# A change to a kernel

A Trainium2 kernel in raw Bass. Each change is traced through the code before it is run; then its result is given, and at the end why.

## The inputs

From the reference program:

~~~python
kernel_name = 'mk_gnn_ffn_d1_gnn_r8_eab8f3'
~~~

The reference program's inputs, by name, type and shape:

~~~text
x: float32 [12500, 256]
src: int32 [212500]
dst: int32 [212500]
L0_gnn_W1: float32 [256, 256]
L0_gnn_att_src1: float32 [1, 4, 64]
L0_gnn_att_dst1: float32 [1, 4, 64]
L0_gnn_b1: float32 [256]
L0_gnn_W2: float32 [256, 256]
L0_gnn_att_src2: float32 [1, 4, 64]
L0_gnn_att_dst2: float32 [1, 4, 64]
L0_gnn_b2: float32 [256]
L0_ffn_Wr: float32 [256, 8]
L0_ffn_br: float32 [8]
L0_ffn_W1: float32 [8, 256, 512]
L0_ffn_b1: float32 [8, 512]
L0_ffn_W2: float32 [8, 512, 256]
L0_ffn_b2: float32 [8, 256]
L0_ffn_gamma: float32 [256]
L0_ffn_beta: float32 [256]
~~~

## The kernel

This version passes the check below. Parts that the changes do not touch are left out, as marked.

~~~python
from contextlib import ExitStack
import concourse.bass as bass
from concourse import mybir
ALU = mybir.AluOpType
ACT = mybir.ActivationFunctionType
AX = mybir.AxisListType
F32 = mybir.dt.float32
BF16 = mybir.dt.bfloat16
I32 = mybir.dt.int32
P = 128
NBLK = 125
T = 18
CAP = P * T
HEADS = 4
STG = 4
GRP = 4
BIG = 1.0e30
SLOPE = 0.2
# ... lines 19 to 21 left out
class Chain:
# ... lines 23 to 25 left out
    def link(self, ins):
        self.n += 1
        ins.then_inc(self.sem, 1)
        self.eng.wait_ge(self.sem, self.base + self.n)
    def steps(self, total, first, last, body):
        pairs = (total - first - last) // 2
        assert first % 2 == 0 and first >= 2 and pairs * 2 == total - first - last
        for b in range(first):
            before = self.n
            body(b, b // 2, b % 2)
            per = self.n - before
        start = self.n
        if pairs:
            with self.eng.Fori(0, pairs) as i:
                for u in range(2):
                    self.base, self.n = i * (2 * per) + (start + u * per), 0
                    body(i * 2 + (first + u), i + first // 2, u)
                    assert self.n == per, (self.n, per)
        self.base, self.n = 0, start + per * 2 * pairs
        for b in range(total - last, total):
            body(b, b // 2, b % 2)
def build(nc, x, src, dst, W1, as1, ad1, b1, W2, as2, ad2, b2, Wr, br, fW1, fb1, fW2, fb2, gamma, beta, out):
    N, D = x.shape
    E, = src.shape
    C = D // HEADS
    KT = D // P
    NX, F = Wr.shape[1], fW1.shape[2]
    FT = F // P
    NB = N // NBLK
    NG = NB // GRP
    HW = D + HEADS
    HWX = D + 2 * HEADS
    GW = D + 2 * HEADS + 1
# ... lines 59 to 76 left out
    with ExitStack() as ctx:
        def sb(name, shape, dt=F32):
            return ctx.enter_context(nc.sbuf_tensor(name, shape, dt))
        def sem(name):
            return ctx.enter_context(nc.semaphore(name))
        bank = {n: ctx.enter_context(nc.psum_tensor(n, [P, 512], F32)) for n in
                ("p_acc", "p_st0", "p_st1", "p_expand", "p_rows", "p_xt", "p_h", "p_small")}
        p_acc, p_expand, p_rows, p_xt, p_h, p_small = (bank[n] for n in ("p_acc", "p_expand", "p_rows", "p_xt", "p_h", "p_small"))
        p_st = [bank["p_st0"], bank["p_st1"]]
        ident = sb("ident", [P, P])
# ... lines 87 to 90 left out
        bias = [sb("bias1", [NBLK, D]), sb("bias2", [NBLK, D])]
# ... lines 92 to 97 left out
        G = [sb(f"G{q}", [P, T, GW]) for q in range(2)]
# ... lines 99 to 110 left out
        xg = [sb(f"xg{q}", [NBLK, GRP, D]) for q in range(2)]
        xng = [sb(f"xng{q}", [NBLK, GRP, D]) for q in range(2)]
        stats = sb("stats", [NBLK, GRP, 6])
        mv = sb("mv", [NBLK, GRP, 2])
        rs = sb("rs", [NBLK, 6, GRP])
        rs_i = sb("rs_i", [NBLK, 2, GRP], I32)
# ... lines 117 to 132 stand in the diff
        run_end = [sb(f"run_end{q}", [P, T]) for q in range(2)]
        penF = [sb(f"penF{q}", [P, HEADS, T + 1]) for q in range(2)]
        penB = [sb(f"penB{q}", [P, HEADS, T + 1]) for q in range(2)]
        whole = [sb(f"whole{q}", [P, 2, HEADS]) for q in range(2)]
        vF = sb("vF", [P, HEADS, T + 1])
        vB = sb("vB", [P, HEADS, T + 1])
        rF = sb("rF", [P, HEADS, T + 1])
        rB = sb("rB", [P, HEADS, T + 1])
# ... lines 141 to 147 stand in the diff
        self_s = sb("self_s", [NBLK, 8, HEADS])
        hs = sb("hs", [NBLK, D])
        num = sb("num", [NBLK, D])
        h1 = sb("h1", [NBLK, D])
        hT = [sb(f"hT{q}", [P, KT, NBLK]) for q in range(2)]
        x1 = [sb(f"x1{q}", [NBLK, D]) for q in range(2)]
        xn2 = [sb(f"xn2{q}", [NBLK, D]) for q in range(2)]
        colsum = sb("colsum", [P, KT, NB])
        mean = sb("mean", [P, KT])
        wr_sb = sb("wr_sb", [P, KT, NX])
# ... lines 158 to 173 left out
            "s_dst", "s_dstf", "s_pad", "s_sampd", "s_sampb", "s_idx", "s_swin", "s_st", "s_stT", "s_starts"))
        x_ok = [sem(f"x_ok{q}") for q in range(2)]
        x_norm, xt_done, xt_copied, h_done, h_copied = (sem(n) for n in ("x_norm", "xt_done", "xt_copied", "h_done", "h_copied"))
        tab_st = [sem(f"tab_st{q}") for q in range(2)]
# ... lines 178 to 184 stand in the diff
                d[n] = [sem(f"{n}_l{l}_{q}") for q in range(2)]
            L.append(d)
        r_mean, r_logit, r_exp, r_sel, r_w, r_wb, r_load, r_ready, r_in, r_exp2, r_exp3, r_arg, r_arg2, r_arg3 = (sem(n) for n in (
# ... lines 188 to 197 left out
        def rsqrt(ch, eps_var, n, r, ri):
            v, y, t = r[:, 1, 0:n], r[:, 0, 0:n], r[:, 2, 0:n]
            vec = nc.vector
            ch.link(vec.tensor_scalar(v, eps_var, LN_EPS, None, ALU.add))
            ch.link(vec.tensor_scalar(ri[:, 0, 0:n], v.bitcast(I32), 1, None, ALU.logical_shift_right))
            ch.link(vec.tensor_scalar(y.bitcast(I32), ri[:, 0, 0:n], -1.0, RSQRT_MAGIC, ALU.mult, ALU.add))
            for _ in range(3):
                ch.link(vec.tensor_tensor(t, y, y, ALU.mult))
                ch.link(vec.tensor_tensor(t, t, v, ALU.mult))
                ch.link(vec.tensor_scalar(t, t, -0.5, 1.5, ALU.mult, ALU.add))
                ch.link(vec.tensor_tensor(y, y, t, ALU.mult))
        block = ctx.enter_context(nc.Block())
        @block.sync
        def _(sp):
            ch = Chain(sp, None)
# ... lines 213 to 231 left out
            def table_group(g, half, q):
                sp.wait_ge(h_copied, g * GRP + GRP)
                sp.dma_start(tabrows[0][:, bass.ds(g * GRP, GRP), :], hout[q][:, :, 0:HW]).then_inc(tab_st[q], 16)
                if not isinstance(g, int) or g < NG - 2:
                    sp.wait_ge(x_norm, g + 1)
                    sp.dma_start(xg[q][:], xrows[:, bass.ds(g * GRP + 2 * GRP, GRP), :]).then_inc(x_ok[q], 16)
            ch.steps(NG, 2, 3, table_group)
            sp.wait_ge(tab_st[0], 16 * ((NG + 1) // 2))
            sp.wait_ge(tab_st[1], 16 * (NG // 2))
            sp.wait_ge(s_starts, 1)
            sp.wait_ge(s_pad, 48)
            for l in range(2):
                s = L[l]
                def load_edges(b, q, s=s):
                    at = sp.value_load(starts_i[0:1, bass.ds(b, 1)], min_val=0, max_val=E - CAP)
                    sp.dma_start(src_w[q][:], src[bass.ds(at, CAP)].rearrange("(p k) -> p k", p=P)).then_inc(s["src_ok"][q], 16)
                    window = dpad[bass.ds(at, CAP)]
                    sp.dma_start(dst_w[q][:], bass.AP(window.tensor, window.offset, [[T, P], [1, T + 2]])).then_inc(s["dst_ok"][q], 16)
                def load_nodes(b, q, s=s, l=l):
                    sp.dma_start(hself[q][:], tabrows[l][:, bass.ds(b, 1), :].rearrange("p b d -> p (b d)")).then_inc(s["self_ok"][q], 16)
                    if l == 1:
# ... lines 253 to 265 stand in the diff
                                     hout[q][:, 0, 0:HW]).then_inc(s["stored"][q], 16)
                    else:
                        sp.wait_ge(s["feat_ok"], b + 1)
                        sp.dma_start(x1rows[:, bass.ds(b, 1), :].rearrange("p b d -> p (b d)"), x1[q][:]).then_inc(s["stored"][q], 16)
# ... lines 270 to 285 stand in the diff
                sp.dma_start(eW1[:, k, :, :], fW1[bass.ds(e, 1), :, :].rearrange("e (t p) f -> p (e t) f", p=P)).then_inc(r_load, 16)
                sp.dma_start(eW2[:, k, :, :], fW2[bass.ds(e, 1), :, :].rearrange("e (t p) n -> p (e t) n", p=P)).then_inc(r_load, 16)
                with nc.allow_non_contiguous_dma(reason="a bias by partition"):
                    sp.dma_start(eb1[:, k, :], fb1[bass.ds(e, 1), :].rearrange("e (t p) -> p (e t)", p=P)).then_inc(r_load, 16)
                sp.dma_start(eb2[:, k, :], fb2[bass.ds(e, 1), :]).then_inc(r_load, 16)
            def load_chunk(g, q):
                sp.dma_start(fxT[q][:], xT_d.rearrange("t p n -> p t n")[:, :, bass.ds(g * CHUNK, CHUNK)]).then_inc(f_ok[q], 16)
                sp.dma_start(xng[q][:], xnrows[:, bass.ds(g * GRP, GRP), :]).then_inc(f_ok[q], 16)
                sp.dma_start(fx1[q][:], x1rows[:, bass.ds(g * GRP, GRP), :]).then_inc(f_ok[q], 16)
            for g in range(2):
                load_chunk(g, g)
            def ffn_chunk(g, half, q):
                sp.wait_ge(f_done, g + 1)
                sp.dma_start(outrows[:, bass.ds(g * GRP, GRP), :], xg[q][:]).then_inc(f_st[q], 16)
# ... lines 300 to 303 left out
            sp.wait_ge(f_st[0], 16 * ((NG + 1) // 2))
            sp.wait_ge(f_st[1], 16 * (NG // 2))
        @block.gpsimd
        def _(pool):
            ch = Chain(pool, None)
# ... lines 309 to 320 left out
            for l in range(2):
# ... lines 322 to 328 left out
                def gather(b, half, q, s=s, l=l):
# ... lines 330 to 335 left out
                    for t in range(T):
                        pool.indirect_dma_start(out=G[q][:, t, 0:HW], out_offset=None, in_=tables[l],
                                                in_offset=bass.IndirectOffsetOnAxis(ap=src_w[q][:, t:t + 1], axis=0),
                                                bounds_check=N - 1, oob_is_err=False).then_inc(s["gathered"][q], 16)
                ch.steps(NB, 2, 2, gather)
        @block.tensor
        def _(pe):
            ch = Chain(pe, None)
            pe.wait_ge(s_const, 6)
            pe.wait_ge(s_in, SETUP_LOADS)
            for l in range(2):
                if l == 1:
                    pe.wait_ge(s_wTc, 1)
                for i in range(KT):
                    for j in range(KT):
                        m = pe.transpose(p_xt[:, (j * KT + i) * P:(j * KT + i + 1) * P], wext[l][:, i, j * P:(j + 1) * P], ident[:])
# ... lines 352 to 354 left out
                for i in range(KT):
                    for j in range(KT):
                        m = pe.matmul(p_small[:, (l * KT + i) * 16:(l * KT + i) * 16 + 2 * HEADS], wT[:, j, i * P:(i + 1) * P], attm[:, l, j, :],
                                      start=(j == 0), stop=(j == KT - 1))
# ... lines 359 to 380 stand in the diff
            for l in range(2):
                s = L[l]
                pe.wait_ge(h_copied, NB)
                if l == 1:
                    pe.wait_ge(L[0]["hh_copied"], NB)
# ... lines 386 to 392 stand in the diff
                            pe.wait_ge(s["st_copied"], n - 1)
                        lo, hi = gi * STG, min(T, gi * STG + STG)
                        bankt = p_st[(gi + q * (NGROUPS_ST % 2)) % 2]
                        for t in range(lo, hi):
# ... lines 397 to 426 stand in the diff
                        pe.wait_ge(s["ft_copied"], b)
                    for t in range(KT):
                        m = pe.transpose(p_xt[:, t * P:t * P + NBLK], f[:, t * P:(t + 1) * P], ident[0:NBLK, 0:NBLK])
                    m.then_inc(s["ft_done"], 1)
                    if l == 0:
                        pe.wait_ge(s["ft_copied"], b + 1)
                        if not (isinstance(b, int) and b == 0):
                            pe.wait_ge(s["hh_copied"], b)
# ... lines 435 to 441 stand in the diff
                m = pe.matmul(p_small[0:1, 0:NX], mean[:, t:t + 1], wr_sb[:, t, :], start=(t == 0), stop=(t == KT - 1))
            m.then_inc(r_logit, 1)
            pe.wait_ge(r_w, 1)
            pe.matmul(p_small[:, 16:16 + TOP_K], ones[:, :], wsel[:, :], start=True, stop=True).then_inc(r_wb, 1)
            pe.wait_ge(r_ready, 1)
            hbank = [p_st[0], p_st[1], p_expand, p_rows]
            obank = [p_acc, p_xt, p_h, p_small]
            def ffn_chunk(g, half, q):
                pe.wait_ge(f_ok[q], half * 48 + 48)
# ... lines 451 to 459 left out
                for j in range(GRP):
                    if not (isinstance(g, int) and g == 0):
                        pe.wait_ge(f_read, g * GRP + (j + 1 - GRP))
# ... lines 463 to 469 left out
        def _(act):
            ch = Chain(act, act_s)
            for l in range(2):
# ... lines 473 to 475 left out
                nc.scalar.copy(wT[:].rearrange("p t n -> p (t n)"), p_xt[:, 0:KT * D]).then_inc(s_wTc, 1)
                act.wait_ge(s_watt, l + 1)
                for i in range(KT):
                    m = nc.scalar.copy(wext[l][:, i, D:HWX], p_small[:, (l * KT + i) * 16:(l * KT + i) * 16 + 2 * HEADS])
                    if i == KT - 1:
# ... lines 481 to 499 stand in the diff
                def pre(b, q, s=s):
                    for gi in range(NGROUPS_ST):
                        act.wait_ge(s["st_done"], b * NGROUPS_ST + gi + 1)
                        if gi == 0 and not (isinstance(b, int) and b == 0):
# ... lines 504 to 516 stand in the diff
                            act.wait_ge(s["hh_done"], b - 1)
                        else:
                            act.wait_ge(s["stored2"][q], half * 16)
                    elif l == 1:
                        act.wait_ge(L[0]["hh_done"], NB)
                    if l == 0:
                        nc.scalar.copy(hT[q][:], p_xt[:, 0:KT * P].rearrange("p (t n) -> p t n", t=KT)[:, :, 0:NBLK]).then_inc(s["ft_copied"], 1)
# ... lines 524 to 530 stand in the diff
                        nc.scalar.copy(hout[q][:, 0, :], p_h[0:NBLK, 0:HWX]).then_inc(s["hh_copied"], 1)
                    else:
                        for t in range(KT):
# ... lines 534 to 541 stand in the diff
            act.wait_ge(r_ready, 1)
            hbank = [p_st[0], p_st[1], p_expand, p_rows]
            def ffn_chunk(g, half, q):
                for n in range(TOP_K * FT):
                    c = g * (TOP_K * FT) + n
                    act.wait_ge(f_hid, c + 1)
                    if n == 0 and not (isinstance(g, int) and g < 2):
                        act.wait_ge(f_out, g * GRP - GRP)
                    nc.scalar.activation(hid[q][:, n, :], hbank[n % 4][:, 0:CHUNK], ACT.Gelu,
                                         bias=eb1[:, n // FT, n % FT:n % FT + 1]).then_inc(f_gelu, 1)
            ch.steps(NG, 2, 3, ffn_chunk)
        @block.vector
        def _(dve):
            vec = nc.vector
            ch = Chain(dve, dve_s)
# ... lines 557 to 581 left out
            def table_group(g, half, q):
                dve.wait_ge(x_ok[q], half * 16 + 16)
                for j in range(GRP):
                    link(vec.bn_stats(stats[:, j, :], xg[q][:, j, :]))
                    dve.sem_inc(wait_here, 1)
                    link(vec.bn_aggr(mv[:, j, :], stats[:, j, :]))
                rsqrt(ch, mv[:, :, 1], GRP, rs, rs_i)
                if not (isinstance(g, int) and g < 2):
                    dve.wait_ge(xt_done, g * GRP - GRP)
                for j in range(GRP):
                    m = vec.tensor_scalar(xng[q][:, j, :], xg[q][:, j, :], mv[:, j, 0:1], rs[:, 0, j:j + 1], ALU.subtract, ALU.mult)
                m.then_inc(x_norm, 1)
            ch.steps(NG, 2, 3, table_group)
            dve.wait_ge(s_stT, 1)
            vec.tensor_copy(starts_i[:], p_small[0:1, 128:128 + NB]).then_inc(s_starts, 1)
            for t_, col in ((vF, 0), (vB, T)):
                link(vec.memset(t_[:, :, col], -BIG))
            for q in range(2):
                link(vec.memset(penF[q][:, :, 0], -BIG))
                link(vec.memset(penB[q][:, :, T], -BIG))
            link(vec.memset(carF[:, 0:1], -BIG))
            link(vec.memset(carB[:, P:P + 1], -BIG))
            link(vec.memset(zeros[:], 0.0))
            for l in range(2):
                s = L[l]
                if l == 0:
                    dve.wait_ge(h_copied, NB)
# ... lines 609 to 737 stand in the diff
            dve.wait_ge(r_logit, 1)
            R = lambda i: rt[:, i, :]
            S = lambda i, k: rt[:, i, k:k + 1]
            link(vec.tensor_tensor(R(2), p_small[0:1, 0:NX], R(0), ALU.add))
            def softmax(dst_i_, src_i_, arg, done):
                link(vec.tensor_reduce(S(5, 0), R(src_i_), AX.X, ALU.max))
                vec.tensor_scalar(R(3), R(src_i_), S(5, 0), None, ALU.subtract).then_inc(arg, 1)
                dve.wait_ge(done, 1)
                link(vec.tensor_reduce(S(5, 1), R(4), AX.X, ALU.add))
# ... lines 747 to 815 left out
~~~

## The check

Each version is built for the chip and then run in the instruction-level simulator with its race detector on. The run must end, and the outputs must be finite and agree with the reference within bounds. A version can fail by a data race, a semaphore race, a deadlock, NaN or inf, wrong values, a read of memory that it has not written, or a refusal by the build. The simulator fills memory that was never written with NaN and refuses most reads of bytes that still belong to an earlier tile.

## Change 1, to the kernel above

~~~diff
--- before.py
+++ after.py
@@ -117,16 +117,13 @@
         xT = [sb(f"xT{q}", [P, KT, NBLK]) for q in range(2)]
         hout = [sb(f"hout{q}", [NBLK, GRP, HWX]) for q in range(2)]
         node = [sb("node1", [NBLK, NB, 2 * HEADS]), sb("node2", [NBLK, NB, 2 * HEADS])]
-        node_parts = sb("node_parts", [NBLK, NB, 3, 2 * HEADS], BF16)
-        node_rest = sb("node_rest", [NBLK, NB, 2 * HEADS])
         src_w = [sb(f"src_w{q}", [P, T], I32) for q in range(2)]
         dst_w = [sb(f"dst_w{q}", [P, T + 2]) for q in range(2)]
         hself = [sb(f"hself{q}", [NBLK, HW]) for q in range(2)]
         xres = [sb(f"xres{q}", [NBLK, D]) for q in range(2)]
         onehot = [sb(f"onehot{q}", [P, T, NBLK]) for q in range(2)]
-        onehotT = sb("onehotT", [NBLK, T, P], BF16)
+        onehotT = sb("onehotT", [NBLK, T, P])
         node_q = [sb(f"node_q{q}", [NBLK, 2 * HEADS]) for q in range(2)]
-        parts_q = [sb(f"parts_q{q}", [NBLK, 3 * 2 * HEADS], BF16) for q in range(2)]
         dloc = sb("dloc", [P, T])
         link_w = sb("link_w", [P, T + 1])
         pen = sb("pen", [P, T + 1])
@@ -141,7 +138,6 @@
         row_pen = sb("row_pen", [HEADS, 2, P])
         carF = sb("carF", [HEADS, P + 1])
         carB = sb("carB", [HEADS, P + 1])
-        expn = [sb(f"expn{q}", [P, T, 2 * HEADS]) for q in range(2)]
         runmax = sb("runmax", [P, T, HEADS])
         alpha = sb("alpha", [P, T, HEADS])
         logit = sb("logit", [P, T, HEADS])
@@ -178,7 +174,7 @@
         L = []
         for l in range(2):
             d = {n: sem(f"{n}_l{l}") for n in (
-                "parts", "onehot_ok", "st_done", "st_copied", "expand_done", "expand_read", "whole_ok", "ends_ok", "rows_done",
+                "onehot_done", "sum_ok", "onehot_ok", "st_done", "st_copied", "expand_done", "expand_read", "whole_ok", "ends_ok", "rows_done",
                 "carry_ok", "back_done", "logit_ok", "exp_ok", "prod_ok", "main_done", "acc_read", "sarg_ok", "sexp_ok",
                 "feat_ok", "ft_done", "ft_copied", "hh_done", "hh_copied", "epi_done")}
             for n in ("src_ok", "dst_ok", "self_ok", "xres_ok", "gathered", "stored", "stored2"):
@@ -253,13 +249,9 @@
                         sp.dma_start(xres[q][:], xrows[:, bass.ds(b, 1), :].rearrange("p b d -> p (b d)")).then_inc(s["xres_ok"][q], 16)
                 for b in range(2):
                     load_edges(b, b)
+                for b in range(2):
                     load_nodes(b, b)
-                def agg_block(b, half, q, s=s, l=l):
-                    last = isinstance(b, int) and b >= NB - 2
-                    if not last:
-                        sp.wait_ge(s["gathered"][q], (half + 1) * (16 * T))
-                        sp.wait_ge(s["onehot_ok"], b + 1)
-                        load_edges(b + 2, q)
+                def store_block(b, q, s=s, l=l):
                     if l == 0:
                         sp.wait_ge(s["hh_copied"], b + 1)
                         sp.dma_start(tabrows[1][:, bass.ds(b, 1), :].rearrange("p b d -> p (b d)"),
@@ -270,16 +262,22 @@
                         sp.dma_start(xnrows[:, bass.ds(b, 1), :].rearrange("p b d -> p (b d)"), xn2[q][:]).then_inc(s["stored"][q], 16)
                         sp.wait_ge(s["ft_copied"], b + 1)
                         sp.dma_start(xT_d.rearrange("t p n -> p t n")[:, :, bass.ds(b * NBLK, NBLK)], hT[q][:]).then_inc(s["stored2"][q], 16)
-                    if not last:
-                        sp.wait_ge(s["epi_done"], b + 1)
-                        load_nodes(b + 2, q)
+                def agg_block(b, half, q, s=s, l=l):
+                    if not (isinstance(b, int) and b >= NB - 2):
+                        sp.wait_ge(s["gathered"][q], (half + 1) * (16 * T))
+                        sp.wait_ge(s["onehot_ok"], b + 1)
+                        load_edges(b + 2, q)
+                    if not (isinstance(b, int) and b == 0):
+                        if not (isinstance(b, int) and b == NB - 1):
+                            sp.wait_ge(s["epi_done"], b)
+                            load_nodes(b + 1, 1 - q)
+                        store_block(b - 1, 1 - q)
                 ch.steps(NB, 2, 2, agg_block)
+                store_block(NB - 1, (NB - 1) % 2)
                 for q in range(2):
                     sp.wait_ge(s["stored"][q], 16 * (l + 1) * (NB // 2))
                     if l == 1:
                         sp.wait_ge(s["stored2"][q], 16 * (NB // 2))
-                if l == 0:
-                    sp.sem_inc(s["parts"], 1)
             sp.wait_ge(r_sel, 1)
             for k in range(TOP_K):
                 e = sp.value_load(sel_i[0:1, k:k + 1], min_val=0, max_val=NX - 1)
@@ -359,22 +357,29 @@
                 m.then_inc(s_watt, 1)
             pe.wait_ge(s_wext, 2)
             xtb, hb = [p_xt, p_rows], [p_h, p_expand]
+            def turn_x(g, j, q):
+                c, k = g * GRP + j, j % 2
+                if j == 0:
+                    pe.wait_ge(x_norm, g + 1)
+                if not (isinstance(c, int) and c < 2):
+                    pe.wait_ge(xt_copied, c - 1)
+                for t in range(KT):
+                    m = pe.transpose(xtb[k][:, t * P:t * P + NBLK], xng[q][:, j, t * P:(t + 1) * P], ident[0:NBLK, 0:NBLK])
+                m.then_inc(xt_done, 1)
             def table_group(g, half, q):
-                pe.wait_ge(x_norm, g + 1)
                 for j in range(GRP):
                     c, k = g * GRP + j, j % 2
-                    early = isinstance(c, int) and c < 2
-                    if not early:
-                        pe.wait_ge(xt_copied, c - 1)
-                    for t in range(KT):
-                        m = pe.transpose(xtb[k][:, t * P:t * P + NBLK], xng[q][:, j, t * P:(t + 1) * P], ident[0:NBLK, 0:NBLK])
-                    m.then_inc(xt_done, 1)
+                    if j < GRP - 1:
+                        turn_x(g, j + 1, q)
+                    elif not (isinstance(g, int) and g == NG - 1):
+                        turn_x(g + 1, 0, 1 - q)
                     pe.wait_ge(xt_copied, c + 1)
-                    if not early:
+                    if not (isinstance(c, int) and c < 2):
                         pe.wait_ge(h_copied, c - 1)
                     for t in range(KT):
                         m = pe.matmul(hb[k][0:NBLK, 0:HWX], xT[k][:, t, :], wext[0][:, t, :], start=(t == 0), stop=(t == KT - 1))
                     m.then_inc(h_done, 1)
+            turn_x(0, 0, 0)
             ch.steps(NG, 2, 3, table_group)
             pe.wait_ge(s_st, 1)
             pe.transpose(p_small[0:1, 128:128 + NB], st_f[:, 4:5], ident[0:NB, 0:NB]).then_inc(s_stT, 1)
@@ -386,7 +391,7 @@
                     pe.wait_ge(L[0]["epi_done"], NB)
                 pe.wait_ge(s_starts, 1)
                 def pre(b, q, s=s):
-                    pe.wait_ge(s["onehot_ok"], b + 1)
+                    pe.wait_ge(s["onehot_done"], b + 1)
                     for gi in range(NGROUPS_ST):
                         n = b * NGROUPS_ST + gi
                         if not (isinstance(n, int) and n < 2):
@@ -397,30 +402,13 @@
                             m = pe.transpose(bankt[0:NBLK, (t - lo) * P:(t - lo + 1) * P], onehot[q][:, t, :], ident[:])
                         m.then_inc(s["st_done"], 1)
                     if not (isinstance(b, int) and b == 0):
-                        pe.wait_ge(s["expand_read"], b)
+                        pe.wait_ge(s["logit_ok"], b)
                     for gi in range(NGROUPS_ST):
                         pe.wait_ge(s["st_copied"], b * NGROUPS_ST + gi + 1)
                         for t in range(gi * STG, min(T, gi * STG + STG)):
-                            m = pe.matmul(p_expand[:, t * 24:t * 24 + 24], onehotT[:, t, :], parts_q[q][:, :], start=True, stop=True)
+                            m = pe.matmul(p_expand[:, t * 8:t * 8 + 8], onehotT[:, t, :], node_q[q][:, :], start=True, stop=True)
                     m.then_inc(s["expand_done"], 1)
-                def agg_block(b, half, q, s=s, l=l):
-                    pe.wait_ge(s["ends_ok"], b + 1)
-                    for i, a in enumerate((rF[:, :, T], whole[q][:, 0, :], rB[:, :, 0], whole[q][:, 1, :])):
-                        m = pe.transpose(p_rows[0:HEADS, i * P:(i + 1) * P], a, ident[:])
-                    m.then_inc(s["rows_done"], 1)
-                    pe.wait_ge(s["carry_ok"], b + 1)
-                    pe.sem_inc(wait_here, 1)
-                    pe.transpose(p_small[:, 0:HEADS], carF[:, 0:P], ident[0:HEADS, 0:HEADS])
-                    pe.transpose(p_small[:, HEADS:2 * HEADS], carB[:, 1:P + 1], ident[0:HEADS, 0:HEADS]).then_inc(s["back_done"], 1)
-                    if not (isinstance(b, int) and b == 0):
-                        pe.wait_ge(s["acc_read"], b)
-                    for t in range(T):
-                        if t % 6 == 0:
-                            pe.wait_ge(s["prod_ok"], b * 3 + (t // 6 + 1))
-                        m = pe.matmul(p_acc[0:NBLK, 0:GW], onehot[q][:, t, :], G[q][:, t, :], start=(t == 0), stop=(t == T - 1))
-                    m.then_inc(s["main_done"], 1)
-                    if not (isinstance(b, int) and b == NB - 1):
-                        pre(b + 1, 1 - q)
+                def features(b, q, s=s, l=l):
                     pe.wait_ge(s["feat_ok"], b + 1)
                     f = h1 if l == 0 else xn2[q]
                     if not (isinstance(b, int) and b == 0):
@@ -435,7 +423,29 @@
                         for t in range(KT):
                             m = pe.matmul(p_h[0:NBLK, 0:HWX], hT[q][:, t, :], wext[1][:, t, :], start=(t == 0), stop=(t == KT - 1))
                         m.then_inc(s["hh_done"], 1)
+                def agg_block(b, half, q, s=s, l=l):
+                    pe.wait_ge(s["ends_ok"], b + 1)
+                    for i, a in enumerate((rF[:, :, T], whole[q][:, 0, :], rB[:, :, 0], whole[q][:, 1, :])):
+                        m = pe.transpose(p_rows[0:HEADS, i * P:(i + 1) * P], a, ident[:])
+                    m.then_inc(s["rows_done"], 1)
+                    pe.wait_ge(s["carry_ok"], b + 1)
+                    pe.sem_inc(wait_here, 1)
+                    pe.transpose(p_small[:, 0:HEADS], carF[:, 0:P], ident[0:HEADS, 0:HEADS])
+                    pe.transpose(p_small[:, HEADS:2 * HEADS], carB[:, 1:P + 1], ident[0:HEADS, 0:HEADS]).then_inc(s["back_done"], 1)
+                    if not (isinstance(b, int) and b == NB - 1):
+                        pre(b + 1, 1 - q)
+                    if not (isinstance(b, int) and b == 0):
+                        pe.wait_ge(s["acc_read"], b)
+                    for t in range(T):
+                        if t % 3 == 0:
+                            pe.wait_ge(s["prod_ok"], b * 6 + (t // 3 + 1))
+                        m = pe.matmul(p_acc[0:NBLK, 0:GW], onehot[q][:, t, :], G[q][:, t, :], start=(t == 0), stop=(t == T - 1))
+                    m.then_inc(s["main_done"], 1)
+                    if not (isinstance(b, int) and b == 0):
+                        features(b - 1, 1 - q)
                 pre(0, 0)
+                ch.steps(NB, 2, 2, agg_block)
+                features(NB - 1, (NB - 1) % 2)
                 ch.steps(NB, 2, 2, agg_block)
             pe.wait_ge(r_mean, 1)
             for t in range(KT):
@@ -481,19 +491,22 @@
                         m.then_inc(s_wext, 1)
             act.wait_ge(s_wext, 2)
             xtb, hb = [p_xt, p_rows], [p_h, p_expand]
+            def copy_x(c, k):
+                act.wait_ge(xt_done, c + 1)
+                if not (isinstance(c, int) and c < 2):
+                    act.wait_ge(h_done, c - 1)
+                nc.scalar.copy(xT[k][:], xtb[k][:, 0:KT * P].rearrange("p (t n) -> p t n", t=KT)[:, :, 0:NBLK]).then_inc(xt_copied, 1)
             def table_group(g, half, q):
                 for j in range(GRP):
                     c, k = g * GRP + j, j % 2
-                    early = isinstance(c, int) and c < 2
-                    act.wait_ge(xt_done, c + 1)
-                    if not early:
-                        act.wait_ge(h_done, c - 1)
-                    nc.scalar.copy(xT[k][:], xtb[k][:, 0:KT * P].rearrange("p (t n) -> p t n", t=KT)[:, :, 0:NBLK]).then_inc(xt_copied, 1)
+                    if not (isinstance(c, int) and c == NB - 1):
+                        copy_x(c + 1, 1 - k)
                     act.wait_ge(h_done, c + 1)
                     if j == 0 and not (isinstance(g, int) and g < 2):
                         act.wait_ge(tab_st[q], half * 16)
                     nc.scalar.copy(node[0][:, bass.ds(c, 1), :].rearrange("p b n -> p (b n)"), hb[k][0:NBLK, D:HWX])
                     nc.scalar.copy(hout[q][:, j, :], hb[k][0:NBLK, 0:HWX]).then_inc(h_copied, 1)
+            copy_x(0, 0)
             ch.steps(NG, 2, 3, table_group)
             for l in range(2):
                 s = L[l]
@@ -504,13 +517,12 @@
                             act.wait_ge(s["expand_done"], b)
                         lo, hi = gi * STG, min(T, gi * STG + STG)
                         nc.scalar.copy(onehotT[:, lo:hi, :], p_st[(gi + q * (NGROUPS_ST % 2)) % 2][0:NBLK, 0:(hi - lo) * P].rearrange("p (t n) -> p t n", n=P)).then_inc(s["st_copied"], 1)
-                def agg_block(b, half, q, s=s, l=l):
-                    act.wait_ge(s["logit_ok"], b + 1)
-                    nc.scalar.activation(G[q][:, :, D:HW], logit[:], ACT.Exp).then_inc(s["exp_ok"], 1)
-                    if not (isinstance(b, int) and b == NB - 1):
-                        pre(b + 1, 1 - q)
-                    act.wait_ge(s["sarg_ok"], b + 1)
-                    nc.scalar.activation(self_s[:, 3, :], self_s[:, 2, :], ACT.Exp).then_inc(s["sexp_ok"], 1)
+                def features(b, half, q, s=s, l=l):
+                    if l == 0:
+                        act.wait_ge(s["sum_ok"], b + 1)
+                        if not (isinstance(b, int) and b == 0):
+                            act.wait_ge(s["ft_done"], b)
+                        nc.scalar.activation(h1[:], num[:], ACT.Relu).then_inc(s["feat_ok"], 1)
                     act.wait_ge(s["ft_done"], b + 1)
                     if not (isinstance(b, int) and b < 2):
                         if l == 0:
@@ -524,7 +536,7 @@
                         act.wait_ge(s["hh_done"], b + 1)
                         if not (isinstance(b, int) and b < 2):
                             act.wait_ge(s["stored"][q], half * 16)
-                        elif b == 0:
+                        elif isinstance(b, int) and b == 0:
                             act.wait_ge(tab_st[0], 16 * ((NG + 1) // 2))
                             act.wait_ge(tab_st[1], 16 * (NG // 2))
                         nc.scalar.copy(node[1][:, bass.ds(b, 1), :].rearrange("p b n -> p (b n)"), p_h[0:NBLK, D:HWX])
@@ -534,8 +546,22 @@
                             m = nc.scalar.activation(hT[q][:, t, :], p_xt[:, t * P:t * P + NBLK], ACT.Copy,
                                                      accum_out=colsum[:, t, bass.ds(b, 1)])
                         m.then_inc(s["ft_copied"], 1)
+                def own_exp(b, s=s):
+                    act.wait_ge(s["sarg_ok"], b + 1)
+                    nc.scalar.activation(self_s[:, 3, :], self_s[:, 2, :], ACT.Exp).then_inc(s["sexp_ok"], 1)
+                def agg_block(b, half, q, s=s, l=l):
+                    if not (isinstance(b, int) and b == 0):
+                        own_exp(b - 1)
+                    act.wait_ge(s["logit_ok"], b + 1)
+                    nc.scalar.activation(G[q][:, :, D:HW], logit[:], ACT.Exp).then_inc(s["exp_ok"], 1)
+                    if not (isinstance(b, int) and b == NB - 1):
+                        pre(b + 1, 1 - q)
+                    if not (isinstance(b, int) and b == 0):
+                        features(b - 1, half - 1 + q, 1 - q)
                 pre(0, 0)
                 ch.steps(NB, 2, 2, agg_block)
+                own_exp(NB - 1)
+                features(NB - 1, (NB - 1) // 2, (NB - 1) % 2)
             for arg, done in ((r_arg, r_exp), (r_arg2, r_exp2), (r_arg3, r_exp3)):
                 act.wait_ge(arg, 1)
                 nc.scalar.activation(rt[:, 4, :], rt[:, 3, :], ACT.Exp).then_inc(done, 1)
@@ -609,129 +635,132 @@
                 else:
                     dve.wait_ge(L[0]["hh_copied"], NB)
                     dve.wait_ge(L[0]["expand_done"], NB)
-                link(vec.tensor_copy(node_parts[:, :, 0, :], node[l][:]))
-                link(vec.tensor_tensor(node_rest[:], node[l][:], node_parts[:, :, 0, :], ALU.subtract))
-                link(vec.tensor_copy(node_parts[:, :, 1, :], node_rest[:]))
-                link(vec.tensor_tensor(node_rest[:], node_rest[:], node_parts[:, :, 1, :], ALU.subtract))
-                link(vec.tensor_copy(node_parts[:, :, 2, :], node_rest[:]))
-                def pre(b, q, s=s, l=l):
-                    dve.wait_ge(s["dst_ok"][q], (b.half if False else 0) + pre_half(b, q) * 16 + 16)
+                def pre(b, half, q, s=s, l=l):
+                    dve.wait_ge(s["dst_ok"][q], half * 16 + 16)
                     if not (isinstance(b, int) and b < 2):
                         dve.wait_ge(s["main_done"], b - 1)
                     elif l == 1:
                         dve.wait_ge(L[0]["main_done"], NB)
                     d = dst_w[q]
-                    link(vec.tensor_copy(node_q[q][:], node[l][:, bass.ds(b, 1), :].rearrange("p b n -> p (b n)")))
-                    link(vec.tensor_copy(parts_q[q][:], node_parts[:, bass.ds(b, 1), :, :].rearrange("p b k n -> p (b k n)")))
                     link(vec.tensor_scalar(dloc[:], d[:, 1:T + 1], block_base[:, bass.ds(b, 1)], None, ALU.subtract))
-                    link(vec.tensor_tensor(link_w[:], d[:, 0:T + 1], d[:, 1:T + 2], ALU.is_equal))
-                    link(vec.tensor_scalar(pen[:], link_w[:], -1.0, BIG, ALU.add, ALU.mult))
-                    link(vec.tensor_scalar(run_end[q][:], link_w[:, 1:T + 1], -1.0, 1.0, ALU.mult, ALU.add))
-                    link(vec.tensor_copy(penF[q][:, :, 1:T + 1], pen[:, 0:T].unsqueeze(1).to_broadcast([P, HEADS, T])))
-                    link(vec.tensor_copy(penB[q][:, :, 0:T], pen[:, 1:T + 1].unsqueeze(1).to_broadcast([P, HEADS, T])))
-                    link(vec.tensor_tensor(whole[q][:, 0, :], d[:, 0:1].to_broadcast([P, HEADS]), d[:, T:T + 1].to_broadcast([P, HEADS]), ALU.is_equal))
-                    link(vec.tensor_tensor(whole[q][:, 1, :], d[:, 1:2].to_broadcast([P, HEADS]), d[:, T + 1:T + 2].to_broadcast([P, HEADS]), ALU.is_equal))
-                    link(vec.tensor_scalar(whole[q][:], whole[q][:], -1.0, BIG, ALU.add, ALU.mult))
+                    vec.tensor_copy(node_q[q][:], node[l][:, bass.ds(b, 1), :].rearrange("p b n -> p (b n)"))
                     link(vec.tensor_tensor(onehot[q][:], node_iota[:, :].unsqueeze(1).to_broadcast([P, T, NBLK]),
                                            dloc[:].unsqueeze(2).to_broadcast([P, T, NBLK]), ALU.is_equal))
+                    dve.sem_inc(s["onehot_done"], 1)
+                    link(vec.tensor_tensor(link_w[:], d[:, 0:T + 1], d[:, 1:T + 2], ALU.is_equal))
+                    vec.tensor_tensor(whole[q][:, 0, :], d[:, 0:1].to_broadcast([P, HEADS]), d[:, T:T + 1].to_broadcast([P, HEADS]), ALU.is_equal)
+                    vec.tensor_tensor(whole[q][:, 1, :], d[:, 1:2].to_broadcast([P, HEADS]), d[:, T + 1:T + 2].to_broadcast([P, HEADS]), ALU.is_equal)
+                    link(vec.tensor_scalar(pen[:], link_w[:], -1.0, BIG, ALU.add, ALU.mult))
+                    vec.tensor_scalar(run_end[q][:], link_w[:, 1:T + 1], -1.0, 1.0, ALU.mult, ALU.add)
+                    vec.tensor_copy(penF[q][:, :, 1:T + 1], pen[:, 0:T].unsqueeze(1).to_broadcast([P, HEADS, T]))
+                    vec.tensor_copy(penB[q][:, :, 0:T], pen[:, 1:T + 1].unsqueeze(1).to_broadcast([P, HEADS, T]))
+                    link(vec.tensor_scalar(whole[q][:], whole[q][:], -1.0, BIG, ALU.add, ALU.mult))
                     dve.sem_inc(s["onehot_ok"], 1)
-                    dve.wait_ge(s["expand_done"], b + 1)
-                    vec.tensor_reduce(expn[q][:], p_expand[:, 0:T * 24].rearrange("p (t k n) -> p t n k", k=3, n=2 * HEADS),
-                                      AX.X, ALU.add).then_inc(s["expand_read"], 1)
-                    dve.wait_ge(s["expand_read"], b + 1)
-                def pre_half(b, q):
-                    return half_of[0]
-                half_of = [0]
-                def agg_block(b, half, q, s=s, l=l):
-                    g = G[q]
-                    dve.wait_ge(s["gathered"][q], (half + 1) * (16 * T))
-                    a_src = g[:, :, D:HW].rearrange("p t h -> p h t")
-                    link(vec.tensor_copy(vF[:, :, 1:T + 1], a_src))
-                    link(vec.tensor_copy(vB[:, :, 0:T], a_src))
-                    def flat(a):
-                        return a[:].rearrange("p h t -> p (h t)")
-                    def scans():
-                        link(vec.tensor_tensor_scan(flat(rF), flat(penF[q]), flat(vF), -BIG, ALU.add, ALU.max))
-                        link(vec.tensor_tensor_scan(flat(rB)[:, ::-1], flat(penB[q])[:, ::-1], flat(vB)[:, ::-1], -BIG, ALU.add, ALU.max))
-                    scans()
-                    dve.sem_inc(s["ends_ok"], 1)
-                    dve.wait_ge(s["rows_done"], b + 1)
-                    rows = p_rows[0:HEADS, :].rearrange("h (i p) -> h i p", p=P)
-                    link(vec.tensor_copy(row_pen[:, 0, :], rows[:, 1, :]))
-                    link(vec.tensor_copy(row_pen[:, 1, :], rows[:, 3, :]))
-                    link(vec.tensor_tensor_scan(carF[:, 1:P + 1], row_pen[:, 0, :], rows[:, 0, :], -BIG, ALU.add, ALU.max))
-                    link(vec.tensor_tensor_scan(carB[:, 0:P][:, ::-1], row_pen[:, 1, :][:, ::-1], rows[:, 2, :][:, ::-1], -BIG, ALU.add, ALU.max))
-                    dve.sem_inc(s["carry_ok"], 1)
-                    dve.wait_ge(s["back_done"], b + 1)
-                    link(vec.tensor_copy(vF[:, :, 0], p_small[:, 0:HEADS]))
-                    link(vec.tensor_copy(vB[:, :, T], p_small[:, HEADS:2 * HEADS]))
-                    scans()
-                    link(vec.memset(vF[:, :, 0], -BIG))
-                    link(vec.memset(vB[:, :, T], -BIG))
-                    a_self, a_dst = expn[q][:, :, 0:HEADS], expn[q][:, :, HEADS:2 * HEADS]
-                    link(vec.tensor_tensor(runmax[:], rF[:, :, 1:T + 1].rearrange("p h t -> p t h"), rB[:, :, 0:T].rearrange("p h t -> p t h"), ALU.max))
-                    link(vec.tensor_tensor(runmax[:], runmax[:], a_self, ALU.max))
-                    link(vec.tensor_tensor(runmax[:], runmax[:], a_dst, ALU.add))
-                    link(vec.scalar_tensor_tensor(runmax[:], runmax[:], SLOPE, runmax[:], ALU.mult, ALU.max))
-                    link(vec.tensor_tensor(alpha[:], g[:, :, D:HW], a_dst, ALU.add))
-                    link(vec.scalar_tensor_tensor(alpha[:], alpha[:], SLOPE, alpha[:], ALU.mult, ALU.max))
-                    link(vec.tensor_tensor(alpha[:], alpha[:], runmax[:], ALU.subtract))
-                    link(vec.tensor_scalar(logit[:], alpha[:], 0.0, None, ALU.min))
-                    dve.sem_inc(s["logit_ok"], 1)
-                    link(vec.tensor_tensor(g[:, :, HW:HW + HEADS], runmax[:], run_end[q][:].unsqueeze(2).to_broadcast([P, T, HEADS]), ALU.mult))
-                    link(vec.tensor_copy(g[:, :, HW + HEADS], run_end[q][:]))
-                    dve.wait_ge(s["exp_ok"], b + 1)
-                    for i in range(3):
-                        t0, t1 = i * 6, i * 6 + 6
-                        hv = g[:, t0:t1, 0:D].rearrange("p t (h c) -> p t h c", h=HEADS)
-                        vec.tensor_tensor(hv, hv, g[:, t0:t1, D:HW].unsqueeze(3).to_broadcast([P, 6, HEADS, C]), ALU.mult).then_inc(s["prod_ok"], 1)
-                    if not (isinstance(b, int) and b == NB - 1):
-                        half_of[0] = half + q
-                        pre(b + 1, 1 - q)
+                def own_loop(b, q, s=s):
                     dve.wait_ge(s["main_done"], b + 1)
                     nq = node_q[q]
                     acc = p_acc[0:NBLK, :]
-                    own, top, arg, es, den = (self_s[:, i, :] for i in (0, 1, 2, 3, 4))
+                    own, top, arg = (self_s[:, i, :] for i in (0, 1, 2))
                     link(vec.tensor_tensor(own, nq[:, 0:HEADS], nq[:, HEADS:2 * HEADS], ALU.add))
+                    link(vec.tensor_scalar(self_s[:, 5, 0:1], acc[:, GW - 1:GW], -1.0, BIG, ALU.add, ALU.mult))
                     link(vec.scalar_tensor_tensor(own, own, SLOPE, own, ALU.mult, ALU.max))
-                    link(vec.tensor_scalar(self_s[:, 5, 0:1], acc[:, GW - 1:GW], -1.0, BIG, ALU.add, ALU.mult))
                     link(vec.tensor_scalar(top, acc[:, HW:HW + HEADS], self_s[:, 5, 0:1], None, ALU.add))
                     link(vec.tensor_tensor(top, top, own, ALU.max))
                     link(vec.tensor_tensor(arg, own, top, ALU.subtract))
                     dve.sem_inc(s["sarg_ok"], 1)
+                def by_head(a):
+                    return a.rearrange("p (h c) -> p h c", h=HEADS)
+                def quotient(b, half, q, s=s, l=l):
+                    acc = p_acc[0:NBLK, :]
+                    es, den = self_s[:, 3, :], self_s[:, 4, :]
                     dve.wait_ge(s["self_ok"][q], half * 16 + 16)
                     dve.wait_ge(s["sexp_ok"], b + 1)
                     link(vec.tensor_tensor(den, acc[:, D:HW], es, ALU.add))
+                    link(vec.tensor_tensor(by_head(hs[:]), by_head(hself[q][:, 0:D]), es.unsqueeze(2).to_broadcast([NBLK, HEADS, C]), ALU.mult))
+                    if l == 0 and not (isinstance(b, int) and b == 0):
+                        dve.wait_ge(s["feat_ok"], b)
+                    link(vec.tensor_tensor(num[:], hs[:], acc[:, 0:D], ALU.add))
+                    dve.sem_inc(s["acc_read"], 1)
                     link(vec.tensor_scalar(den, den, 1e-16, None, ALU.max))
                     link(vec.reciprocal(den, den))
-                    def by_head(a):
-                        return a.rearrange("p (h c) -> p h c", h=HEADS)
-                    link(vec.tensor_tensor(by_head(hs[:]), by_head(hself[q][:, 0:D]), es.unsqueeze(2).to_broadcast([NBLK, HEADS, C]), ALU.mult))
-                    link(vec.tensor_tensor(num[:], hs[:], acc[:, 0:D], ALU.add))
-                    dve.sem_inc(s["acc_read"], 1)
                     link(vec.tensor_tensor(by_head(num[:]), by_head(num[:]), den.unsqueeze(2).to_broadcast([NBLK, HEADS, C]), ALU.mult))
+                    link(vec.tensor_tensor(num[:], num[:], bias[l][:], ALU.add))
                     if l == 0:
-                        link(vec.tensor_tensor(num[:], num[:], bias[0][:], ALU.add))
                         dve.sem_inc(s["epi_done"], 1)
-                        if not (isinstance(b, int) and b == 0):
-                            dve.wait_ge(s["ft_done"], b)
-                        vec.tensor_scalar(h1[:], num[:], 0.0, None, ALU.max).then_inc(s["feat_ok"], 1)
+                        dve.sem_inc(s["sum_ok"], 1)
                     else:
-                        link(vec.tensor_tensor(num[:], num[:], bias[1][:], ALU.add))
                         dve.wait_ge(s["xres_ok"][q], half * 16 + 16)
                         if not (isinstance(b, int) and b < 2):
                             dve.wait_ge(s["stored"][q], half * 32)
                             dve.wait_ge(s["ft_done"], b - 1)
                         link(vec.tensor_tensor(x1[q][:], num[:], xres[q][:], ALU.add))
                         dve.sem_inc(s["epi_done"], 1)
-                        link(vec.bn_stats(stats[:, 0, :], x1[q][:]))
-                        dve.sem_inc(wait_here, 1)
-                        link(vec.bn_aggr(mv[:, 0, :], stats[:, 0, :]))
-                        rsqrt(ch, mv[:, 0, 1:2], 1, rs, rs_i)
-                        vec.tensor_scalar(xn2[q][:], x1[q][:], mv[:, 0, 0:1], rs[:, 0, 0:1], ALU.subtract, ALU.mult).then_inc(s["feat_ok"], 1)
-                half_of[0] = 0
-                pre(0, 0)
+                def norm(b, q, s=s):
+                    link(vec.bn_stats(stats[:, 0, :], x1[q][:]))
+                    dve.sem_inc(wait_here, 1)
+                    link(vec.bn_aggr(mv[:, 0, :], stats[:, 0, :]))
+                    rsqrt(ch, mv[:, 0, 1:2], 1, rs, rs_i)
+                    vec.tensor_scalar(xn2[q][:], x1[q][:], mv[:, 0, 0:1], rs[:, 0, 0:1], ALU.subtract, ALU.mult).then_inc(s["feat_ok"], 1)
+                def agg_block(b, half, q, s=s, l=l):
+                    g = G[q]
+                    later = not (isinstance(b, int) and b == 0)
+                    dve.wait_ge(s["gathered"][q], (half + 1) * (16 * T))
+                    a_src = g[:, :, D:HW].rearrange("p t h -> p h t")
+                    vec.tensor_copy(vF[:, :, 1:T + 1], a_src)
+                    link(vec.tensor_copy(vB[:, :, 0:T], a_src))
+                    def flat(a):
+                        return a[:].rearrange("p h t -> p (h t)")
+                    def scans():
+                        vec.tensor_tensor_scan(flat(rF), flat(penF[q]), flat(vF), -BIG, ALU.add, ALU.max)
+                        link(vec.tensor_tensor_scan(flat(rB)[:, ::-1], flat(penB[q])[:, ::-1], flat(vB)[:, ::-1], -BIG, ALU.add, ALU.max))
+                    scans()
+                    dve.sem_inc(s["ends_ok"], 1)
+                    if later:
+                        own_loop(b - 1, 1 - q)
+                    dve.wait_ge(s["rows_done"], b + 1)
+                    rows = p_rows[0:HEADS, :].rearrange("h (i p) -> h i p", p=P)
+                    vec.tensor_copy(row_pen[:, 0, :], rows[:, 1, :])
+                    link(vec.tensor_copy(row_pen[:, 1, :], rows[:, 3, :]))
+                    vec.tensor_tensor_scan(carF[:, 1:P + 1], row_pen[:, 0, :], rows[:, 0, :], -BIG, ALU.add, ALU.max)
+                    link(vec.tensor_tensor_scan(carB[:, 0:P][:, ::-1], row_pen[:, 1, :][:, ::-1], rows[:, 2, :][:, ::-1], -BIG, ALU.add, ALU.max))
+                    dve.sem_inc(s["carry_ok"], 1)
+                    if later:
+                        quotient(b - 1, half - 1 + q, 1 - q)
+                    dve.wait_ge(s["back_done"], b + 1)
+                    vec.tensor_copy(vF[:, :, 0], p_small[:, 0:HEADS])
+                    link(vec.tensor_copy(vB[:, :, T], p_small[:, HEADS:2 * HEADS]))
+                    scans()
+                    vec.memset(vF[:, :, 0], -BIG)
+                    vec.memset(vB[:, :, T], -BIG)
+                    dve.wait_ge(s["expand_done"], b + 1)
+                    spread = p_expand[:, 0:T * 8].rearrange("p (t n) -> p t n", n=8)
+                    a_self, a_dst = spread[:, :, 0:HEADS], spread[:, :, HEADS:2 * HEADS]
+                    link(vec.tensor_tensor(runmax[:], rF[:, :, 1:T + 1].rearrange("p h t -> p t h"), rB[:, :, 0:T].rearrange("p h t -> p t h"), ALU.max))
+                    link(vec.tensor_tensor(alpha[:], g[:, :, D:HW], a_dst, ALU.add))
+                    link(vec.tensor_tensor(runmax[:], runmax[:], a_self, ALU.max))
+                    link(vec.scalar_tensor_tensor(alpha[:], alpha[:], SLOPE, alpha[:], ALU.mult, ALU.max))
+                    link(vec.tensor_tensor(runmax[:], runmax[:], a_dst, ALU.add))
+                    link(vec.scalar_tensor_tensor(runmax[:], runmax[:], SLOPE, runmax[:], ALU.mult, ALU.max))
+                    link(vec.tensor_tensor(alpha[:], alpha[:], runmax[:], ALU.subtract))
+                    link(vec.tensor_scalar(logit[:], alpha[:], 0.0, None, ALU.min))
+                    dve.sem_inc(s["logit_ok"], 1)
+                    vec.tensor_tensor(g[:, :, HW:HW + HEADS], runmax[:], run_end[q][:].unsqueeze(2).to_broadcast([P, T, HEADS]), ALU.mult)
+                    link(vec.tensor_copy(g[:, :, HW + HEADS], run_end[q][:]))
+                    if not (isinstance(b, int) and b == NB - 1):
+                        pre(b + 1, half + q, 1 - q)
+                    dve.wait_ge(s["exp_ok"], b + 1)
+                    for i in range(6):
+                        t0, t1 = i * 3, i * 3 + 3
+                        hv = g[:, t0:t1, 0:D].rearrange("p t (h c) -> p t h c", h=HEADS)
+                        vec.tensor_tensor(hv, hv, g[:, t0:t1, D:HW].unsqueeze(3).to_broadcast([P, 3, HEADS, C]), ALU.mult).then_inc(s["prod_ok"], 1)
+                    if l == 1 and later:
+                        norm(b - 1, 1 - q)
+                pre(0, 0, 0)
                 ch.steps(NB, 2, 2, agg_block)
+                own_loop(NB - 1, (NB - 1) % 2)
+                quotient(NB - 1, (NB - 1) // 2, (NB - 1) % 2)
+                if l == 1:
+                    norm(NB - 1, (NB - 1) % 2)
             dve.wait_ge(L[1]["ft_copied"], NB)
             link(vec.tensor_reduce(mean[:], colsum[:], AX.X, ALU.add))
             vec.tensor_scalar(mean[:], mean[:], 1.0 / N, None, ALU.mult).then_inc(r_mean, 1)
~~~

### Trace

1. The diff by hunk:
- Buffers: `node_parts`, `node_rest`, `parts_q`, `expn` go; `onehotT` becomes F32.
- Semaphores: `parts` goes; `onehot_done`, `sum_ok` come.
- SP: `store_block` split out, node loads and stores moved one block later.
- PE setup: `turn_x` runs one tile ahead (p_xt/p_rows, xng).
- PE `pre`: waits `onehot_done` and `logit_ok`; matmul into `p_expand`, 8 columns per t, from `node_q`.
- PE `agg_block`: `features` split out, `pre(b+1)` before the main matmuls, `prod_ok` in six steps; the calls after `pre(0, 0)` change.
- ACT: `copy_x` one tile ahead; relu to `h1`; `own_exp` and `features` one block late.
- DVE: node splitting removed, `own_loop`, `quotient`, `norm` one block late, several links dropped.

2. Space and operands. `onehotT` grows from 4608 to 9216 bytes per partition. `expn` frees 2 × 576 and the node parts free more, so growth is small. The expand matmul takes F32 `onehotT` and F32 `node_q`, 18 × 8 = 144 columns in one bank. DVE then reads `spread` from PSUM with every other tensor in SBUF, one PSUM input each. Legal.

3. Setup pipeline. Does `turn_x(c+1)` overwrite a bank still being copied? For c=0, tile 1 uses p_rows, fresh. For c=1, `turn_x` of tile 2 waits `xt_copied` ≥ 1, so tile 0 has left p_xt. ACT's `copy_x(c + 1, 1 - k)` waits `h_done` ≥ c, which means tile c-1's matmul has read that xT. At j=3 `turn_x(g + 1, 0, 1 - q)` waits `x_norm` ≥ g+2. DVE reaches that after `xt_done` ≥ 4(g+1)-4 = 4g, already posted. The last group skips the call, and ACT skips it at c = NB-1. No cycle.

4. Edge blocks, b=0. DVE `pre(0)` posts `onehot_done` 1, PE transposes, ACT copies, PE posts `expand_done` 1. DVE scans, `ends_ok` 1, `rows_done`, `carry_ok`, `back_done`, then `logit_ok` 1. PE is in `pre(1)` needing `onehot_done` 2, which DVE posts in its own `pre(1)` right after `logit_ok`. Then `exp_ok` 1 and `prod_ok` 1 to 6, which match `b * 6 + (t // 3 + 1)`. `main_done` 1.

5. b=1. DVE's `own_loop(0)` waits `main_done` 1, posts `sarg_ok` 1; ACT's `own_exp(0)` comes first in its block 1, so `quotient(0)` gets `sexp_ok` 1. PE's p_acc matmuls wait `acc_read` 1, posted after the last read of `acc`. ACT `features(0)` waits `sum_ok` 1, posts `feat_ok` 1, and PE `features(0)` posts `ft_done` 1. The next `quotient(1)` waits `feat_ok` 1 before it rewrites `num`. These balance.

6. Buffer reuse. `node_q[1-q]` is read by `own_loop(b-1)` before `pre(b+1)` rewrites it, with links between. `onehot[1-q]` is rewritten after `main_done` ≥ b. `p_expand` is rewritten after `logit_ok` ≥ b+1. SP's `load_nodes(b + 1, 1 - q)` waits `epi_done` ≥ b, posted after the hself product. In layer 0 the final value of `epi_done` is NB, as PE later expects. The one-block delay itself closes.

7. Dropped links. Example: the `vF` copy is unlinked, then the `vB` copy is linked before `scans()`. VectorE is a strict FIFO and each consumer follows a waited later instruction, so the stale read described in the Trainium skill's VectorE page, which needs no intervening op or semaphore, does not arise here. The head-column `whole` writes also have a linked `pen` between them and the `whole` scaling.

8. The tail of the PE layer body. The hunk adds `ch.steps(NB, 2, 2, agg_block)` and `features(NB - 1, (NB - 1) % 2)` after `pre(0, 0)`, and the old `ch.steps(NB, 2, 2, agg_block)` remains as a context line. Is that a misreading? The header says 7 old lines and 29 new. Added lines are 20 for `agg_block` plus 2, that is 22, with 7 context lines: 29. So PE runs all NB blocks twice per layer; ACT and DVE run them once.

9. Does the second pass block? At its start, in layer 0, the counts already stand at `ends_ok` = `carry_ok` = NB, `prod_ok` = 6·NB, `onehot_done` = NB, `st_copied` = NB·NGROUPS_ST, `logit_ok` = NB, `acc_read` = NB, and `feat_ok` = `ft_copied` = NB. The largest thresholds in the pass equal these. `hh_copied` is at least NB-1, and ACT reaches NB by itself. Nothing waits for ever, so a deadlock does not follow. PE goes through with every wait already met, hence with no ordering against new work.

10. What runs beside it? After `hh_copied` NB and `expand_done` NB (given by the first pass), DVE enters layer 1. Its `pre(0, 0, 0)` waits `L[0]["main_done"]` ≥ NB, which the first pass also reached. It then writes `node_q[0]` and `onehot[0]`. PE's repeated block 0 reads `onehot[0]` as stationary data in its 18 matmuls, and the repeated `pre` calls read `onehot` and `node_q`. Once the first pass has posted NB, no increment from the repeat is awaited by that DVE write. Write and read are unordered.

11. A second one: the repeated `features(0, 0)` writes p_h with only `feat_ok` 1 and `ft_copied` 1 needed. ACT's copies of p_h for block NB-1 to `node[1]` and `hout` follow `hh_done` NB. PE had waited only for `hh_copied` NB-1, so the bank has a TensorE write unordered with a ScalarE read. The Trainium skill's PSUM page calls this a collision when simultaneous. G[0] also is read again while layer 1 gathers may refill it; the gather waits are left out, so no claim is made there.

12. Semaphores. The extra increments that other engines wait for come from the same PE queue on layer-own names, and the waits of other engines were met by the first pass, so no different producer enters.

13. Weighing. The rest of the reordering traces clean. The duplicated PE sweep is certain. Its waits are all stale, so the first failure should be unordered accesses to `onehot`/`node_q` or p_h around the end of layer 0, found by the race detector before outputs are compared. Wrong values or a semaphore complaint would be later or less likely.

Verdict before the run: it fails with a data race (chance of passing: 3 in 100).

### Result

The version failed with a data race.

~~~text
RaceCondition: Single-core race (core 0)
WRITE(G0) without proper synchronization with prior op READ(G0) which is PE instruction #6860, but this WRITE is only synchronized with PE instructions through #6817. The current op is SDMA packets on SWDGE queue 0 (qPoolDynamic) engines 0,1,2,3,4,5,6,7,8,9,10,11,12,13,14,15 (#1801 on engine 0).
Prior Instruction I-2331 :  PE Matmult wait:S[prod_ok_l0]>=1 out=[dt.float32@p_acc_set:[[512, 125], [1, 265]]] in=[dt.float32@G0_set:[[4770, 128], [1, 265]], dt.float32@onehot0_set:[[2250, 128], [1, 125]]] start_tensor_calc=True stop_tensor_calc=False tile_size=(128, 128) tile_position=(0, 0) 
Current Instruction I-1034 :  PL DMACopy out=[dt.float32@G0_set:[[4770, 128], [1, 260]]] in=[dt.float32@table2_set:[[260, 12500], [1, 260]], dt.int32@src_w0_set:[[18, 128], [1, 1]], R[Pool_val_12499_1032]] queue=qPoolDynamic mode=Copy oob_is_err=False cce_op=AluOpType.bypass single_packet=False ant_dge_precooked=False  update:S[gathered_l1_0]+=16
~~~

## Trying a fix

Steps 8 and 11 found it. Matmult I-2331 (PE #6860), waiting only for `prod_ok_l0` >= 1, is the repeated block 0 reading G0, while the layer 1 gather (`gathered_l1_0`) is synchronized only through #6817. The leftover second `ch.steps` must go, keeping the sweep before `features`.

~~~diff
--- before.py
+++ after.py
@@ -447,5 +447,4 @@
                 ch.steps(NB, 2, 2, agg_block)
                 features(NB - 1, (NB - 1) % 2)
-                ch.steps(NB, 2, 2, agg_block)
             pe.wait_ge(r_mean, 1)
             for t in range(KT):
~~~

With one sweep per layer, `main_done` ends at NB and no TensorE read of G0, `onehot` or `node_q` follows it in that layer, so layer 1 refills are ordered. The remaining risk is a fault the early stop hid: layer 1 with its delayed `norm`, the counts of `stored`, or the left-out gather waits. The printed counts close for one sweep, so a pass is likely. Chance of passing: 88 in 100.

The patched version passed the check.

The run confirms that the leftover sweep was the only fault that the check reports; no chip ran the patched version. The patch cures the fault: PE's late reads are gone, and no wait was added. It gives up no overlap and no intended part of the change, and the printed code shows no other doubled `ch.steps`. The trace's `onehot`, `node_q` and `p_h` overlaps went with it, untested one by one.

## Why change 1 failed

The deciding rule is in the message: a write needs synchronisation with the prior read. A count alone orders a refill only if no read of the old data comes after the increment that is awaited; a later read needs an order of its own. Before the change, PE's one `ch.steps(NB, 2, 2, agg_block)` per layer supplied that: the last block's main matmuls post the final `main_done`, and nothing after them reads `G`.

On a chip the race is real, as only a completion wait orders a gather after PE's read. The reported read, however, feeds a `p_acc` result that is thrown away: layer 1's first matmul has `start=(t == 0)`. Visible harm from this pair does not follow. The unordered `p_h` write could collide with ACT's read, if timing allowed; not run.

The trace in hindsight. The forecast was right. Step 8 decided it, by counting 22 added and 7 context lines and finding the second `ch.steps`; recounted, the figures hold. Step 9 is false where it says "The largest thresholds in the pass equal these": in the repeat, `acc_read`, `logit_ok`, `feat_ok` and `ft_copied` are awaited only to NB-1: the first two are awaited to `b` with `b` at most NB-1, and `features` stops at block NB-2. Its finding of no deadlock stands. Step 2 is false where it says "growth is small": with NB = 100, `node_parts`, `node_rest`, `parts_q` and `expn` free 4800 + 3200 + 96 + 1152 = 9248 bytes per partition against the 4608 that `onehotT` adds, so the use of SBUF shrinks. Step 13 put the first report on "`onehot`/`node_q` or p_h", while the message names `G0`, which step 11 mentioned but left open because the gather waits are left out. The message settles that doubt.

To carry over. When a diff moves a loop body and adds its driving call, read the context lines after the insertion for the old call: a repeated sweep over counters already at their final values does not hang but can run unordered beside the next phase's writes.
